# A change to a kernel

A Trainium2 kernel in raw Bass. Each change is traced through the code before it is run; then its result is given, and at the end why.

## The inputs

From the reference program:

~~~python
kernel_name = 'mk_gnn_preln_d4_gnn_r32_0d3510'
~~~

The reference program's inputs, by name, type and shape:

~~~text
x: float32 [3125, 128]
src: int32 [103125]
dst: int32 [103125]
edge_attr_16: float32 [103125, 16]
edge_weight: float32 [103125]
L0_gnn_W: float32 [128, 128]
L0_gnn_b: float32 [128]
L1_gnn_Wq: float32 [4, 128, 32]
L1_gnn_Wk: float32 [4, 128, 32]
L1_gnn_Wv: float32 [4, 128, 32]
L2_gnn_W_self: float32 [2, 128, 128]
L2_gnn_b_self: float32 [2, 128]
L2_gnn_W_neigh: float32 [2, 128, 128]
L2_gnn_b_neigh: float32 [2, 128]
L2_gnn_layer_bias: float32 [2, 128]
L2_gnn_W_agg: float32 [128, 128]
L2_gnn_b_agg: float32 [128]
L3_gnn_W: float32 [128, 128]
L3_gnn_edge_w: float32 [16, 128]
L3_gnn_b: float32 [128]
~~~

## The kernel

This version passes the check below. Parts that the changes do not touch are left out, as marked.

~~~python
from contextlib import ExitStack
from itertools import count
import concourse.bass as bass
from concourse import mybir
from concourse.alu_op_type import AluOpType as ALU
F32 = mybir.dt.float32
BF16 = mybir.dt.bfloat16
I32 = mybir.dt.int32
ACT = mybir.ActivationFunctionType
AX = mybir.AxisListType
N = 3125
E = 103125
D = 128
P = 125
TILES = N // P
WIN = 5
WINDOWS = N // WIN
WPT = P // WIN
# ... lines 19 to 33 left out
HEADS, HID = 4, 32
# ... lines 35 to 40 left out
COLS = 20
# ... lines 42 to 64 left out
def chained(eng, sem, start=0):
    done = [start]
    def link(ins):
        done[0] += 1
        ins.then_inc(sem, 1)
        eng.wait_ge(sem, done[0])
# ... lines 71 to 78 left out
def start_rows(eng, out, in_, done):
    eng.dma_start(out[0:EVEN], in_[0:EVEN]).then_inc(done, 16)
    eng.dma_start(out[EVEN:P], in_[EVEN:P]).then_inc(done, 16)
# ... lines 82 to 89 left out
def layer_norm(nc, dve, link, X, norm, var_ready, std_ready, inv_ready):
    stats, mv, rstd, lift = norm
    for s, (a, b) in enumerate(NORM_PARTS):
# ... lines 93 to 102 left out
def scale_rows(nc, act, X, H, norm, var_ready, std_ready, inv_ready, h_ready):
    stats, mv, rstd, lift = norm
    for s, (a, b) in enumerate(NORM_PARTS):
# ... lines 106 to 113 left out
def window_starts(nc, T, starts, X, ident, ones, iota, iota_tile, irregular, sort):
    JOINT, PIECES = 4, 9
    WIDE = TILES + 1
    PADDED = (CHUNKS + JOINT - 1) // JOINT * JOINT
    SIDE = JOINT * WIDE
    assert PADDED % (JOINT * PIECES) == 0 and WPT == TILES
    used = []
    with ExitStack() as c:
# ... lines 122 to 142 left out
        before = e(nc.sbuf_tensor(unique("before"), [TILES, TILES], F32))
        pairs = e(nc.sbuf_tensor(unique("pairs"), [SIDE, SIDE], F32))
# ... lines 145 to 147 left out
        first = e(nc.sbuf_tensor(unique("first"), [TILES, WPT], F32))
# ... lines 149 to 176 left out
        def vector(dve):
# ... lines 178 to 188 left out
            blocks = ident[0:SIDE, 0:SIDE].rearrange("p (j h) -> p j h", h=WIDE)
            link(nc.vector.tensor_reduce(fold[:], blocks.rearrange("p j h -> p h j"), axis=AX.X, op=ALU.add))
            link(nc.vector.tensor_reduce(same[:], blocks, axis=AX.X, op=ALU.add))
# ... lines 192 to 224 left out
            link(nc.vector.tensor_tensor(first[:], upto[:], hist[:], ALU.subtract))
            link(nc.vector.tensor_scalar(first[:], first[:], off_ps[:, 0:1], float(E - SEEN), ALU.add, ALU.min))
            link(nc.vector.tensor_copy(first_i[:], first[:]))
            marks["starts"] = count[0]
            link(nc.vector.tensor_scalar(end[:], upto[:], off_ps[:, 0:1], None, ALU.add))
            link(nc.vector.scalar_tensor_tensor(over[:], first[:], 1.0, end[:], ALU.mult, ALU.subtract))
# ... lines 231 to 237 left out
        def _(pe):
# ... lines 239 to 252 left out
            for k, n in enumerate((P, EGROUPS // EG, TILES)):
# ... lines 254 to 256 left out
        def _(sp):
# ... lines 258 to 260 left out
            with nc.allow_non_contiguous_dma(reason="an edge a row, and two of every edge group"):
# ... lines 262 to 265 left out
            with nc.allow_non_contiguous_dma(reason="runs of twenty edges, and one destination of every block"):
# ... lines 267 to 299 left out
def place_batches(nc, T, pool, sort, slots, first, end):
    fetch_batch(nc, T, sort, first)
    for b in range(first, end):
# ... lines 303 to 311 left out
def fetch_weights(sp, T, W, raw, parts, raw_in, rest_in):
    sources = (T["L0_gnn_W"], T["L2_gnn_W_self"][0], T["L2_gnn_W_self"][1], T["L2_gnn_W_neigh"][0],
               T["L2_gnn_W_neigh"][1], T["L2_gnn_W_agg"])
    for k, w in enumerate(sources):
        sp.dma_start(raw[:, k, :], w).then_inc(raw_in, 16)
    for k, name in enumerate(("Wq", "Wk", "Wv")):
# ... lines 318 to 321 left out
    for k, b in enumerate(rows):
        sp.dma_start(parts[0:1, 2 * k:2 * k + 2, :], b.rearrange("(o l) d -> o l d", o=1)).then_inc(rest_in, 16)
    for k, name in enumerate(("L0_gnn_b", "L2_gnn_b_agg", "L3_gnn_b")):
# ... lines 325 to 328 left out
        ins = nc.tensor.transpose(flipped[:, k // 4, (k % 4) * D:(k % 4 + 1) * D], raw[:, k, :], ident[:])
    ins.then_inc(turned, 1)
def keep_weights(nc, dve, W, parts, flipped, rest_in, turned, moved):
    dve.wait_ge(turned, 1)
    for k, name in enumerate(TURNED):
# ... lines 334 to 338 left out
def edge_slots(nc, T, W, starts, X, H, norm, ident, keys, w_parts, w_last16, w_last, steps, gathered, ones, irregular, sort, slots,
# ... lines 340 to 342 left out
    with ExitStack() as c:
# ... lines 344 to 346 left out
        rows = e(nc.sbuf_tensor(unique("rows"), [P, BLOCKS, KINDS - 1, SEEN], I32))
# ... lines 348 to 376 left out
        HALF = COLS // 2
# ... lines 378 to 384 left out
        nothing = e(nc.sbuf_tensor(unique("nothing"), [FULL, LISTS * SLOT], F32))
# ... lines 386 to 416 left out
        def _(pool):
# ... lines 418 to 433 left out
            for b in range(BLOCKS):
                for k, name in enumerate(("src", "dst", "edge_weight")):
# ... lines 436 to 441 left out
        def _(dve):
# ... lines 443 to 457 left out
            for b in range(SORT_BLOCKS):
                for k in range(2):
                    first, n = k * HALF, COLS - k * HALF
                    ins = nc.vector.tensor_tensor(alike[k][:, b].rearrange("p d (c e) -> p d c e", e=2),
                                                  list_of2[:, b, first:first + HALF].unsqueeze(2).broadcast_to([P, HALF, n // 2, 2]),
                                                  list_of[:, b, first:].rearrange("p (c e) -> p c e", e=2).unsqueeze(1)
# ... lines 464 to 553 left out
        def _(act):
            scale_rows(nc, act, X, H, norm, var_ready, std_ready, inv_ready, h_ready)
            for b in range(BLOCKS):
                for h in range(2):
                    act.wait_ge(turn_done, 2 * b + h + 1)
                    for k, out in enumerate((src_f, dst_in, weight)):
                        out = out[:].rearrange("p (w h) -> p h w", h=2)[:, h, b * P:(b + 1) * P]
                        nc.scalar.copy(out, turned[:, h, k * P:(k + 1) * P]).then_inc(copied, 1)
# ... lines 562 to 564 left out
            for k in range(2):
                if k:
                    act.wait_ge(rest_ready, 1)
                nc.scalar.copy(w_last16[:, :, k], tenth).then_inc(rounded, 1)
                nc.scalar.copy(w_parts[:, :, k], twice).then_inc(rounded, 1)
    return used
def adjacency(nc, T, counts, logs, weightsT, ident, keys, w_parts, w_last, steps, out_degree, in_parts, sort, slots, used_before):
    G = 2 * GRP
    ROUNDS = (TILES + 3) // 4
    after = [[0, 1], [2, 3], [4], [5], [6]]
# ... lines 575 to 577 left out
    DROPS = [[], [(2, 2)], [(2, 3)], [(1, 0)], [(1, 1)]]
    used = []
    with ExitStack() as c:
# ... lines 581 to 596 left out
        weighed = sem("pairs_weighed")
# ... lines 598 to 613 left out
        def known(t):
            return isinstance(t, int)
        def has(t):
            return not known(t) or t >= 0
# ... lines 618 to 642 left out
        def _(dve):
# ... lines 644 to 651 left out
            def tile(t, u):
                for q in range(NGRP):
                    b = (NGRP * u + q) % 2
                    if has(t - 1):
# ... lines 656 to 659 left out
                    if has(t - 1) or q >= 2:
# ... lines 661 to 663 left out
                    nc.vector.tensor_tensor(pair_weight[:, b, :, 0:WEIGHED].rearrange("p k g (a e) -> p k g a e", e=2),
                                            pair.unsqueeze(1).broadcast_to([P, 3, WEIGHED, FULL // 2, 2]),
                                            twice(w_parts, 3, WEIGHED, t, q).rearrange("p (k g) a e -> p k g a e", k=3),
                                            ALU.mult).then_inc(weighed, 1)
                    for back, p in DROPS[q]:
                        if has(t - back):
# ... lines 670 to 678 left out
        def _(pe):
# ... lines 680 to 695 left out
            def tile(t, u):
                for q in range(NGRP):
# ... lines 698 to 704 left out
                    pe.wait_ge(weighed, t * NGRP + (q + 1))
# ... lines 706 to 713 left out
                    if q == 0 and has(t - 2):
                        ins = sum_degrees(t - 2, u, b)
                    ins.then_inc(grouped, 1)
                    if has(t - 1):
# ... lines 718 to 725 left out
        def _(act):
# ... lines 727 to 729 left out
            def keep_degrees(t, b):
                nc.scalar.copy(row_of(degree_parts, t), built[b][0:P, SPARE:SPARE + TILES]).then_inc(summed, 1)
            def copy_round(t, u, r):
# ... lines 733 to 740 left out
                for p, (first, end) in enumerate(PIECES):
                    if r == first and has(t - 2):
                        act.wait_ge(log_stored[p][u], (t - u) * 16)
                nc.scalar.activation(log[:, u, here], flipped[0:P, b, 0:n], ACT.Ln, bias=tiny[:]).then_inc(straight, 1)
            def scale_last_pair(t, u, q):
                b = (NGRP * u + q) % 2
                act.wait_ge(made, t * NGRP + (q + 1))
                if has(t - 1) or q >= 2:
# ... lines 749 to 752 left out
            def tile(t, u):
                scale_last_pair(t, u, 0)
                act.wait_ge(free, t + 1)
                for q in range(NGRP):
# ... lines 757 to 762 left out
                    for c, out in enumerate((cT, wT)):
                        o = out[:, u, 0:N].rearrange("p (a w k) -> p w a k", w=WPT, k=WIN)[:, q * GRP:(q + 1) * GRP]
                        if c == 0 and q == 0 and has(t - 2):
                            keep_degrees(t - 2, b)
                        nc.scalar.copy(o, seen[:, :, c]).then_inc(copied, 1)
                    if has(t - 1):
# ... lines 769 to 777 left out
        def _(sp):
# ... lines 779 to 781 left out
            order = [(back, p) for each in DROPS for back, p in each]
# ... lines 783 to 796 left out
            def tile(t, u):
                if has(t - 2):
                    turned_landed(t - 2, u)
                if has(t - 1):
                    landed(t - 1, 1 - u)
                for back, p in order:
                    if has(t - back):
# ... lines 804 to 806 left out
                if has(t - 1):
# ... lines 808 to 813 left out
            for p, (first, end) in enumerate(PIECES):
# ... lines 815 to 823 left out
def general_adjacency(nc, T, counts, logs, weightsT, iota, iota_tile, out_degree, in_parts):
# ... lines 825 to 827 left out
    with ExitStack() as c:
# ... lines 829 to 863 left out
        with nc.Fori(0, TILES) as t:
            with nc.Fori(0, TILES) as a:
                with nc.Block() as block:
# ... lines 867 to 899 left out
                    def _(pe):
                        def step(k, first=False, last=False):
                            pe.wait_ge(made, k * 2 + 4)
                            for j in range(STEP):
                                edge = dict(start=first and j == 0, stop=last and j == STEP - 1)
# ... lines 905 to 907 left out
                        step(0, first=True)
# ... lines 909 to 917 left out
                    def _(sp):
                        sp.wait_ge(copied, 1)
                        sp.wait_ge(logged, 2)
                        with nc.allow_non_contiguous_dma(reason="a block of a wider array"):
                            for k, out in enumerate((logs, weightsT, counts)):
# ... lines 923 to 947 left out
def move_tiles(nc, act, XT, flipped, turned, moved, before):
    for r, a0, n in quads():
        act.wait_ge(turned, before + r + 1)
        nc.scalar.copy(XT[:, a0 * P:(a0 + n) * P], flipped[:, r % 2, 0:n * P]).then_inc(moved, 1)
def gcn_layer(nc, T, counts, X, H, W, ones, out_degree, sort, slots, used_before):
    BUFS = 5
    own = []
    with ExitStack() as c:
# ... lines 956 to 987 left out
        def _(act):
# ... lines 989 to 991 left out
            for k in range(7):
                n = min(512, N - 512 * k)
                if k % 2:
                    nc.scalar.copy(aggT[:, 512 * k:512 * k + n], agg[:, k, 0:n]).then_inc(agg_moved, 1)
# ... lines 996 to 1021 left out
        def _(pe):
            pe.sem_inc(used, BUFS)
            nc.tensor.matmul(last[:, 0:D], ones[0:1, 0:P], W["bias"][0:1, 0, :], start=True, stop=True).then_inc(bias_done, 1)
            def turn(i, first=False, last_turn=False):
                for u in range(BUFS):
                    pe.wait_ge(scaled_done, i * BUFS + (u + 1))
                    pe.wait_ge(loaded[u], i * 32 + 32)
                    for k in range(7):
                        n = min(512, N - 512 * k)
                        ins = nc.tensor.matmul(agg[:, k, 0:n], scaled[:, u, :], block_in[:, u, 512 * k:512 * k + n],
                                               start=(first and u == 0), stop=(last_turn and u == BUFS - 1))
                    ins.then_inc(used, 1)
            turn(0, first=True)
# ... lines 1035 to 1046 left out
def regular_gcn_layer(nc, T, counts, X, H, W, ones, out_degree, sort, slots, used_before):
    BUFS = 5
    own = []
    with ExitStack() as c:
# ... lines 1051 to 1085 left out
        def _(act):
# ... lines 1087 to 1089 left out
            for k in range(7):
                n = min(512, N - 512 * k)
                if k % 2:
                    nc.scalar.copy(aggT[:, 512 * k:512 * k + n], agg[:, k, 0:n]).then_inc(agg_moved, 1)
# ... lines 1094 to 1127 left out
        def _(pe):
            pe.sem_inc(used, BUFS)
            nc.tensor.matmul(last[:, 0:D], ones[0:1, 0:P], W["bias"][0:1, 0, :], start=True, stop=True).then_inc(bias_done, 1)
            def turn(i, first=False, last_turn=False):
                for u in range(BUFS):
                    pe.wait_ge(scaled_done, i * (5 * BUFS) + 5 * (u + 1))
                    pe.wait_ge(loaded[u], i * 32 + 32)
                    for j in range(3):
                        for k in range(7):
                            n = min(512, N - 512 * k)
                            ins = nc.tensor.matmul(agg[:, k, 0:n], parts[:, u, j, :], block_in[:, u, 512 * k:512 * k + n],
                                                   start=(first and u == 0 and j == 0),
                                                   stop=(last_turn and u == BUFS - 1 and j == 2))
                    ins.then_inc(used, 1)
            turn(0, first=True)
# ... lines 1143 to 1202 left out
def project(nc, HT, W, QT, keysT, V):
# ... lines 1204 to 1207 left out
    with ExitStack() as c:
# ... lines 1209 to 1242 left out
        def _(act):
# ... lines 1244 to 1246 left out
            for r, a0, m in quads():
                if r % 2:
                    act.wait_ge(v_ready, r + 1)
                    act.wait_ge(v_moved, r)
                    nc.scalar.copy(V[:, a0:a0 + m, :].rearrange("p a d -> p (a d)"), out[0:P, 2 + r % 2, 0:m * D]).then_inc(v_moved, 1)
# ... lines 1252 to 1267 left out
def fetch_last_layer(nc, T, sp, last):
    with nc.allow_non_contiguous_dma(reason="runs of five edges, and one destination of every group"):
# ... lines 1270 to 1275 left out
    for half in range(2):
        for k in range(2):
            at = half * SECOND_ROWS + k * SLOT
            sp.dma_start(last["quad_mix"][at:at + EDIM, k, :], T["L3_gnn_edge_w"]).then_inc(last["in"], 16)
LAST_LOADS = 3 + EG + 4 + 1
def attention(nc, T, logs, keysT, X, H, QT, V, ident, last):
    PW = 4 * P
    PIECE = 2 * PW
    PAIR = 2 * HID
    GROUPS = len(quads())
    LAST = GROUPS - 1
    PIECES = [(p, PIECE * p, min(PIECE, N - PIECE * p)) for p in range((N + PIECE - 1) // PIECE)]
    TAIL = PIECES[-1][2]
# ... lines 1289 to 1297 stand in the diff
    with ExitStack() as c:
        e = c.enter_context
        sem = recorded_semaphores(nc, e, used)
        log_in = e(nc.sbuf_tensor(unique("log_in"), [P, N], F32))
        key = e(nc.sbuf_tensor(unique("key"), [D, 2, 2, P], F32))
        extra = e(nc.sbuf_tensor(unique("score"), [P, 2 * HEADS - 1, N], F32))
        rows = [H[:].rearrange("p t d -> p (t d)")[:, 0:N]] + [extra[:, k] for k in range(2 * HEADS - 1)]
        score = [rows[HEADS * u:HEADS * (u + 1)] for u in range(2)]
        one_by_one = {(0, 0)}
        def both_heads(u, first):
            k = HEADS * u + first - 1
            return extra[:, k:k + 2]
        rise = e(nc.sbuf_tensor(unique("rise"), [P, 2, 2 * PIECE], F32))
        weighed = e(nc.sbuf_tensor(unique("weighed"), [P, RING, HEADS, P], F32))
        peaks = e(nc.sbuf_tensor(unique("peaks"), [P, 2, HEADS, 2, len(PIECES)], F32))
        tiny = e(nc.sbuf_tensor(unique("tiny"), [P, 1], F32))
        shift = e(nc.sbuf_tensor(unique("shift"), [P, 2, HEADS], F32))
        total = e(nc.sbuf_tensor(unique("total"), [P, 2, HEADS], F32))
        share = e(nc.sbuf_tensor(unique("share"), [P, HEADS], F32))
        mixed_copy = e(nc.sbuf_tensor(unique("mixed_copy"), [D, P], F32))
        raw = e(nc.psum_tensor(unique("raw"), [P, HEADS, 512], F32))
# ... lines 1319 to 1325 stand in the diff
        tensor_go = sem("tensor_go")
        scored = sem("scored")
        risen = sem("risen")
        summed = sem("logs_added")
        added = sem("rise_added")
        shifted = sem("shifted")
# ... lines 1332 to 1336 left out
        moved_act = sem("moved_by_act")
        moved_dve = sem("moved_by_dve")
        valued = sem("values_summed")
        mix_copied = sem("mix_copied")
        mix_turned = sem("mix_turned")
        norm_steps = sem("norm_steps")
        finished = sem("finished")
        block = e(nc.Block())
        def known(t):
# ... lines 1346 to 1357 stand in the diff
            with eng.Fori(1, TILES // 2) as i:
                body(i * 2, 0)
                body(i * 2 + 1, 1)
            body(TILES - 1, 0)
            body(TILES, 1)
            body(TILES + 1, 0)
        def wait_moved(eng, t, a):
            if a in BY_ACT:
                eng.wait_ge(moved_act, t * len(BY_ACT) + by_act[a + 1])
            else:
                eng.wait_ge(moved_dve, t * (TILES - len(BY_ACT)) + by_dve[a + 1])
        def wait_slot(eng, t, a):
            if a >= RING:
                eng.wait_ge(valued, t * TILES + (a - RING + 1))
            elif not (known(t) and t == 0):
                before = TILES - 1 if a == 0 else TILES - 1 - RING + a
                eng.wait_ge(valued, t * TILES + (before + 1 - TILES))
        @block.sync
        def _(sp):
# ... lines 1377 to 1390 left out
            with nc.allow_non_contiguous_dma(reason="a part of a wider row"):
# ... lines 1392 to 1395 left out
                def tile(t, u):
                    next_logs(t)
                    sp.wait_ge(scored, t * GROUPS + GROUPS)
# ... lines 1399 to 1406 left out
        def _(pe):
            def score_group(t, u, g):
                if g == 0:
                    pe.wait_ge(key_loaded[u], (t - u) * 32 + 64)
                if not (known(t) and t == 0 and g == 0):
                    pe.wait_ge(risen, t * (2 * GROUPS) + 2 * g)
                    pe.wait_ge(summed, t * SUMS + 2 * g)
                pe.sem_inc(tensor_go, 1)
                if g < LAST:
                    for i in range(2):
                        for j in range(2):
                            part = slice(j * PAIR + i * HID, j * PAIR + (i + 1) * HID)
                            ins = nc.tensor.matmul(raw[:, 2 * i + j, 0:PW], key[part, u, g % 2, :], QT[part, PW * g:PW * (g + 1)],
                                                   start=True, stop=True)
                else:
                    for h in range(HEADS):
# ... lines 1423 to 1468 stand in the diff
        def _(act):
# ... lines 1470 to 1479 stand in the diff
                                         raw[:, 2 * half:2 * half + 2, 0:n], ACT.Relu, scale=1.0 / SLOPE - 1.0).then_inc(risen, 1)
            def exp_head(t, u, k):
                h = (2, 3, 0, 1)[k]
                act.wait_ge(added, t * (2 * GROUPS) + (2 * (GROUPS - 1) + k // 2 + 1))
                if k == 0:
                    act.wait_ge(shifted, t + 1)
                    if not (known(t) and t == 0):
                        act.wait_ge(finished, t * 1)
                nc.scalar.activation(score[u][h], score[u][h], ACT.Exp, bias=shift[:, u, h:h + 1],
                                     accum_out=total[:, u, h:h + 1]).then_inc(exped, 1)
            def steepen(t, u):
                act.wait_ge(summed, t * SUMS + SUMS)
                nc.scalar.activation(peaks[:, u, :, 1, :], peaks[:, u, :, 0, :], ACT.Copy, scale=1.0 / SLOPE).then_inc(steepened, 1)
            def keep_positive(t, u):
                act.wait_ge(exped, t * HEADS + HEADS)
                nc.scalar.activation(total[:, u, :], total[:, u, :], ACT.Relu, bias=tiny[:]).then_inc(totalled, 1)
# ... lines 1496 to 1502 stand in the diff
                nc.scalar.copy(mixed_copy[:], mixedT).then_inc(mix_copied, 1)
            def tile(t, u):
                for g in range(GROUPS):
                    if has(t):
# ... lines 1507 to 1530 stand in the diff
                if not (known(t) and t < 2):
                    dve.wait_ge(turned, t * TILES + (min(8 * p + 8, TILES) - 2 * TILES))
# ... lines 1533 to 1538 stand in the diff
                    if g < LAST:
                        h = 2 * (g % 2) + k
                        halves = lambda x: x[:, at:at + w].rearrange("p (j n) -> p j n", j=2)
                        seen = raw[:, 2 * k:2 * k + 2, 0:PW]
                    else:
                        h = k
                        halves = lambda x: x[:, at:at + w]
                        seen = raw[:, h, 0:w]
                    nc.vector.tensor_tensor_reduce(out=halves(score[u][h]), in0=seen, in1=halves(log_in[:]), scale=1.0, scalar=FLOOR,
                                                   op0=ALU.add, op1=ALU.max, accum_out=peaks[:, u, h, 0, p:p + 1]).then_inc(summed, 1)
            def find_shift(t, u):
                dve.wait_ge(steepened, t + 1)
                if not (known(t) and t < 2):
                    dve.wait_ge(exped, t * HEADS - HEADS)
                nc.vector.tensor_reduce(shift[:, u, :], peaks[:, u].rearrange("p h s n -> p h (s n)"), axis=AX.X, op=ALU.max,
                                        negate=True).then_inc(shifted, 1)
# ... lines 1555 to 1561 stand in the diff
                dve.wait_ge(norm_steps, t + 1)
                dve.wait_ge(mix_turned, t + 2)
                own = row_of(X, t) if not known(t) else X[:, t, :]
                for h in range(HEADS):
                    head = slice(h * HID, (h + 1) * HID)
                    ins = nc.vector.scalar_tensor_tensor(own[:, head], mixed[:, head], share[:, h:h + 1], own[:, head], ALU.mult, ALU.add)
# ... lines 1568 to 1582 stand in the diff
            dve.sem_inc(finished, 1)
            all_tiles(dve, tile)
        @block.gpsimd
        def _(pool):
            def tile(t, u):
                for g in range(GROUPS):
# ... lines 1589 to 1596 stand in the diff
                            h = 2 * (g % 2) + 1 - k
                            nc.gpsimd.tensor_tensor(score[u][h][:, here], score[u][h][:, here],
                                                    rise[:, b, PIECE * (1 - k):PIECE * (2 - k)], ALU.add).then_inc(added, 1)
                            continue
                        pool.wait_ge(summed, t * SUMS + (2 * g + 2 * k + 2))
                        risen_pair = rise[:, b, TAIL * first:TAIL * (first + 2)].rearrange("p (k n) -> p k n", k=2)
                        if (u, first) in one_by_one:
                            nc.gpsimd.tensor_tensor(score[u][first][:, here], score[u][first][:, here], risen_pair[:, 0], ALU.add)
                            nc.gpsimd.tensor_tensor(score[u][first + 1][:, here], score[u][first + 1][:, here], risen_pair[:, 1],
                                                    ALU.add).then_inc(added, 1)
                        else:
                            pair = both_heads(u, first)[:, :, here]
                            nc.gpsimd.tensor_tensor(pair, pair, risen_pair, ALU.add).then_inc(added, 1)
# ... lines 1610 to 1630 left out
def fetch_weight_slice(sp, weightsT, ring, loaded, chunk, first, n):
# ... lines 1632 to 1634 left out
    start_rows(sp, ring[:, slot, 0:n, :], weightsT[first:first + n, :, cols].rearrange("t p c -> p t c"), loaded[slot])
def weighted_layers(nc, T, weightsT, ring, loaded, X, H, HT, Z, W, ones, per_node, ident, sort, slots):
    per = TILES // SLICE
    order = weight_groups()
    groups = [(step, t0, n) for step in range(2) for t0, n in order[step]]
    half = len(order[0])
# ... lines 1641 to 1643 left out
    for G, (step, t0, n) in enumerate(groups):
        mine = [(step, t, min(2, t0 + n - t)) for t in range(t0, t0 + n, 2)]
        pairs_of.append(range(len(pairs), len(pairs) + len(mine)))
        pairs += mine
    pairs_in_step = len(pairs) // 2
    place = [{t: k for k, (s, t, m) in enumerate(pairs) if s == step} for step in range(2)]
    with ExitStack() as c:
# ... lines 1651 to 1654 left out
        mixed = e(nc.sbuf_tensor(unique("mixed"), [P, 2, D], F32))
# ... lines 1656 to 1671 left out
        added = e(nc.semaphore(unique("rows_added")))
# ... lines 1673 to 1677 left out
        def _(sp):
            with nc.allow_non_contiguous_dma(reason="some columns of some tiles"):
                for G, (step, t0, n) in enumerate(groups):
                    if G < 2 or step == 1 and G - half < kept:
# ... lines 1682 to 1687 left out
        def _(act):
            for k, (step, t, m) in enumerate(pairs):
                act.wait_ge(turned, k + 1)
                nc.scalar.copy(HT[:, t * P:(t + m) * P], flipped[:, k % 2, 0:m * P]).then_inc(moved, 1)
        @block.vector
        def _(dve):
            link = chained(dve, row_steps)
            def total_group(G):
                step, t0, n = groups[G]
                dve.wait_ge(chunk_used, per * (G + 1))
                if step:
                    dve.wait_ge(moved, max(place[0][t] for t in range(t0, t0 + n, 2)) + 1)
                nc.vector.tensor_tensor(total[:, G % 2, 0:n * P], agg[:, G % 2, 0:n * P], HT[:, t0 * P:(t0 + n) * P],
                                        ALU.add).then_inc(totalled, 1)
            def make_rows(k):
# ... lines 1703 to 1707 left out
                for i in range(m):
                    ins = nc.vector.scalar_tensor_tensor(mixed[:, i, :], lin[:, k % 2, i, 0:D], per_node[:, t + i:t + i + 1],
                                                         self_part[:, i, :], ALU.mult, ALU.add)
                link(ins)
                nc.vector.scalar_tensor_tensor(into[:, t:t + m, :], mixed[:, 0:m, :], SLOPE, mixed[:, 0:m, :], ALU.mult,
                                               ALU.max).then_inc(rows_done, 1)
            def add_output(k):
                step, t, m = pairs[k]
                dve.wait_ge(multiplied, k - pairs_in_step + 1)
                nc.vector.tensor_tensor(X[:, t:t + m, :], X[:, t:t + m, :], out[:, 0:m, :], ALU.add).then_inc(added, 1)
# ... lines 1718 to 1730 left out
        def _(pe):
            for i, at in enumerate((3, 4, 1)):
                ins = nc.tensor.matmul(bias_ps[:, i, :], ones[0:1, 0:P], W["bias"][0:1, at, :], start=True, stop=True)
            ins.then_inc(bias_done, 1)
            def sum_slice(G, j):
# ... lines 1736 to 1741 left out
                if not (step and G - half < kept):
                    before = sum(1 for x in range(slot, chunk + 1, SLOTS2) if not half * per <= x < (half + kept) * per)
                    pe.wait_ge(loaded[slot], 32 * before)
                if step and G == half:
                    last = max(k for k, (s, t, m) in enumerate(pairs[:pairs_in_step])
# ... lines 1747 to 1777 left out
            def multiply_output(G):
                for k in pairs_of[G]:
                    step, t, m = pairs[k]
                    pe.wait_ge(moved, k + 1)
                    if k > pairs_in_step:
                        pe.wait_ge(added, k - pairs_in_step)
# ... lines 1784 to 1787 left out
            for G in range(len(groups) + 1):
                for j in range(per):
                    if G < len(groups):
                        sum_slice(G, j)
                    if G:
                        if j == 0:
                            apply_weights(G - 1)
                        elif j == 2:
                            turn_rows(G - 1)
                        elif j == 3 and groups[G - 1][0]:
                            multiply_output(G - 1)
def general_edges(nc, T, src_i, dst_i, dst_rel, attr, attrT, mix, index, gathered, message, acc, bias, ident,
                  iota, iota_tile, projected):
    with ExitStack() as c:
# ... lines 1802 to 1816 left out
        with nc.Fori(0, TILES) as t:
            with nc.Block() as block:
# ... lines 1819 to 1834 left out
                def _(pe):
                    pe.sem_inc(reduced, 1)
                    def group(g, first=False, last=False):
# ... lines 1838 to 1846 left out
                        for k in range(EG):
                            ins = nc.tensor.matmul(sums[:], message[:, 0, k, :], hot[:, k, :], start=first and k == 0,
                                                   stop=last and k == EG - 1)
                        ins.then_inc(reduced, 1)
                    group(0, first=True)
# ... lines 1852 to 1877 left out
def edge_layer(nc, T, X, HT, W, ones, ident, iota, iota_tile, irregular, projected, block_base, slots, last):
# ... lines 1879 to 1892 left out
    with ExitStack() as c:
        e = c.enter_context
        rows = e(nc.sbuf_tensor(unique("xw_rows"), [P, TILES, D], F32))
# ... lines 1896 to 1914 left out
        def load_block(sp, b):
            u = b % BLOCK_BUFFERS
            by_half = slots[b].rearrange("r (j l x) w -> r j l (x w)", l=2, x=2)
            for half in range(2):
                at = half * SECOND_ROWS
                sp.dma_start(pay[:, u, :, at:at + 2 * SLOT], by_half[:, :, half, :]).then_inc(slots_in[u], 16)
# ... lines 1921 to 1927 left out
        with ExitStack() as c1:
# ... lines 1929 to 1950 left out
            def _(pool):
# ... lines 1952 to 1958 left out
                for half in range(2):
                    nc.gpsimd.affine_select(out=ramp[:, 2 * half:2 * half + 2], in_=ramp[:, 2 * half:2 * half + 2],
                                            compare_op=ALU.not_equal, fill=1.0, base=-EDIM - half * SECOND_ROWS,
# ... lines 1962 to 2001 left out
            def _(act):
                for r, a0, n in quads():
                    act.wait_ge(multiplied, r + 1)
                    nc.scalar.copy(rows[:, a0:a0 + n, :].rearrange("p a d -> p (a d)"), lin[:, r % 2, 0:n * D]).then_inc(copied, 1)
                def round_list(r):
                    _, s0, n = fours[r]
                    act.wait_ge(listed, r + 1)
                    nc.scalar.copy(table[:, s0:s0 + n, 0, :], strided[:, r % 2, 0:n * D].rearrange("p (s d) -> p s d", d=D)
                                   ).then_inc(rounded, 1)
                def round_rest(r):
                    _, s0, n = fours[r]
                    act.wait_ge(left, 2 * r if r else 1)
                    nc.scalar.copy(table[:, s0:s0 + n, 1, :], rest[:, r % 3, 0:n, :]).then_inc(rounded, 1)
# ... lines 2015 to 2046 left out
        with ExitStack() as c2:
# ... lines 2048 to 2061 left out
            HALF = EG * D // 2
# ... lines 2063 to 2072 left out
            added = e(nc.semaphore(unique("sums_added")))
# ... lines 2074 to 2088 left out
            def _(sp):
# ... lines 2090 to 2104 left out
                with nc.allow_non_contiguous_dma(reason="runs of five edges"):
# ... lines 2106 to 2116 left out
            def _(act):
                def keep_slots(r):
# ... lines 2119 to 2121 left out
                    nc.scalar.copy(pay_t16[:, r % 2, :], tr_ps[:, 0:FULL]).then_inc(s_kept, 1)
                    nc.scalar.copy(pay_t[:, r % 2, :], tr_ps[:, 0:FULL]).then_inc(s_kept, 1)
                def copy_mixed(r):
                    act.wait_ge(s_mixed, r + 1)
                    need(act, s_sent, r - 1)
                    nc.scalar.copy(edge_mix[:, r % 2, :].rearrange("p (l n) -> p l n", l=2), mixed_ps[:, :, 0:2 * D]
                                   ).then_inc(s_copied, 1)
                def keep_attributes(g):
                    act.wait_ge(turned, g + 1)
                    need(act, factored, g - 1)
                    nc.scalar.copy(attrT[:, g % 2, :], flat).then_inc(kept, 1)
# ... lines 2133 to 2143 left out
            def _(pe):
# ... lines 2145 to 2158 left out
                def mix_attributes(r):
                    need(pe, s_copied, r)
                    for half in range(2):
                        rows = slice(half * SECOND_ROWS, half * SECOND_ROWS + 2 * SLOT)
                        ins = nc.tensor.matmul(mixed_ps[:, half, 0:2 * D], pay_t[rows, r % 2, :],
# ... lines 2164 to 2190 left out
                def factors(g):
                    pe.wait_ge(kept, g + 1)
                    need(pe, made, g)
                    need(pe, added, g)
# ... lines 2195 to 2227 left out
            def _(dve):
# ... lines 2229 to 2260 left out
                def add_item(g):
                    base = dve.value_load(base_i[0:1, FIRST + g:FIRST + g + 1], min_val=0, max_val=N - 1)
                    dve.wait_ge(reduced, g + 1)
                    need(dve, added, g)
                    need(dve, s_added, blocks_added[0])
                    nc.vector.tensor_tensor(acc[:, bass.ds(base, SPAN)], acc[:, bass.ds(base, SPAN)], sums, ALU.add).then_inc(added, 1)
                    items_added[0] += 1
                def add_block(b):
# ... lines 2269 to 2271 left out
                    need(dve, added, items_added[0])
# ... lines 2273 to 2295 left out
        with ExitStack() as c3:
            e = c3.enter_context
            back = e(nc.psum_tensor(unique("back"), [P, 2, 512], F32))
            turned = e(nc.semaphore(unique("acc_turned")))
            added = e(nc.semaphore(unique("acc_added")))
# ... lines 2301 to 2303 left out
            def _(pe):
                for r, a0, n in quads():
                    if r >= 2:
                        pe.wait_ge(added, r - 1)
# ... lines 2308 to 2311 left out
            def _(dve):
                for r, a0, n in quads():
                    dve.wait_ge(turned, r + 1)
                    part = X[:, a0:a0 + n, :].rearrange("p a d -> p (a d)")
                    nc.vector.tensor_tensor(part, part, back[:, r % 2, 0:n * D], ALU.add).then_inc(added, 1)
            @block.sync
            def _(sp):
                out = T["out"].rearrange("(t p) f -> p t f", p=P)
                for r, a0, n in quads():
                    sp.wait_ge(added, r + 1)
                    start_rows(sp, out[:, a0:a0 + n, :], X[:, a0:a0 + n, :], stored)
                sp.wait_ge(stored, 32 * len(quads()))
def program(nc, T):
# ... lines 2325 to 2337 left out
    with ExitStack() as whole:
# ... lines 2339 to 2398 left out
        with sb("HT", [D, LISTS * DEPTH]) as HT:
            with ExitStack() as steps:
# ... lines 2401 to 2404 left out
                def first_weights(sp):
                    with nc.allow_non_contiguous_dma(reason="some columns of some tiles"):
# ... lines 2407 to 2431 left out
~~~

## The check

Each version is built for the chip and then run in the instruction-level simulator with its race detector on. The run must end, and the outputs must be finite and agree with the reference within bounds. A version can fail by a data race, a semaphore race, a deadlock, NaN or inf, wrong values, a read of memory that it has not written, or a refusal by the build. The simulator fills memory that was never written with NaN and refuses most reads of bytes that still belong to an earlier tile.

## Change 1, to the kernel above

~~~diff
--- before.py
+++ after.py
@@ -1289,9 +1289,16 @@
     SUMS = 2 * LAST + HEADS
     assert LAST == 2 * (len(PIECES) - 1) and TAIL == P
     RING = 6
-    VALUES = ((12, 13, 14, 15), (16, 17, 18), (19, 20, 21), (22, 23, 24), (0, 1, 2, 3), (4, 5, 6, 7), (8, 9, 10, 11))
-    LATE = 4
-    BY_ACT = (0, 2, 3, 4, 6, 7, 8, 10, 11)
+    TURNS_OLD = ((8, 9, 10, 11), (12, 13, 14, 15), (16, 17, 18, 19), (20, 21, 22, 23), (24,), (), ())
+    TURNS_NEW = ((), (), (), (), (0, 1, 2), (3, 4, 5), (6, 7))
+    SUMS_OLD = ((3, 4, 5, 6, 7), (8, 9, 10, 11, 12), (13, 14, 15), (16, 17, 18, 19, 20), (21, 22, 23, 24), (), ())
+    SUMS_NEW = ((), (), (), (), (), (0, 1, 2), ())
+    MIX_STEP = LAST
+    MIX_AFTER = 6
+    COPY_STEP = 4
+    SWAPPED = LAST - 1
+    BETWEEN = 5
+    BY_ACT = (0, 4, 5, 7)
     by_act = [sum(1 for x in BY_ACT if x < a) for a in range(TILES + 1)]
     by_dve = [a - by_act[a] for a in range(TILES + 1)]
     used = []
@@ -1319,7 +1326,9 @@
         probsT = e(nc.psum_tensor(unique("probsT"), [P, 3, 512], F32))
         values_ps = e(nc.psum_tensor(unique("mixed_values"), [D, 512], F32))
         mixedT = values_ps[:, 0:P]
-        mixed = probsT[:, 0, 0:D]
+        bank_turn = lambda a: a if a <= MIX_AFTER else a + 1
+        before_in_bank = {bank_turn(a): a for a in range(TILES)}
+        mixed = probsT[:, (MIX_AFTER + 1) % 3, 0:D]
         key_loaded = [sem(f"key_loaded{u}") for u in range(2)]
         log_loaded = [sem(f"log_loaded{p}") for p in range(len(PIECES))]
         vector_go = sem("vector_go")
@@ -1346,12 +1355,8 @@
             return isinstance(t, int)
         def has(t):
             return not known(t) or 0 <= t < TILES
-        def values_of(t, g):
-            if g < LATE:
-                return (t - 2, VALUES[g]) if has(t - 2) else (t, ())
-            return (t - 1, VALUES[g]) if has(t - 1) else (t, ())
-        def values_before(t, g):
-            return values_of(t, g - 1) if g else values_of(t - 1, GROUPS - 1)
+        def blocks(old, new, t, u, g):
+            return ([(t - 2, u, a) for a in old[g] if has(t - 2)] + [(t - 1, 1 - u, a) for a in new[g] if has(t - 1)])
         def all_tiles(eng, body):
             body(0, 0)
             body(1, 1)
@@ -1423,46 +1428,51 @@
                         head = slice(h * HID, (h + 1) * HID)
                         ins = nc.tensor.matmul(raw[:, h, 0:TAIL], key[head, u, h // 2, :], QT[head, PW * g:N], start=True, stop=True)
                 ins.then_inc(scored, 1)
+            def wait_bank(t, place):
+                if place == MIX_AFTER + 4:
+                    pe.wait_ge(finished, t + 1)
+                    wait_moved(pe, t, before_in_bank[place - 6])
+                elif place >= 3:
+                    wait_moved(pe, t, before_in_bank[place - 3])
+                elif not (known(t) and t == 0):
+                    wait_moved(pe, t - 1, (23, 24, 22)[place])
             def turn_probs(t, u, a):
                 if a == 0:
                     pe.wait_ge(exped, t * HEADS + HEADS)
-                if a >= 3:
-                    wait_moved(pe, t, a - 3)
-                elif not (known(t) and t == 0):
-                    wait_moved(pe, t - 1, (24, 22, 23)[a])
-                if a == 6 and not (known(t) and t == 0):
-                    pe.wait_ge(finished, t + 1)
-                b = a % 3
+                place = bank_turn(a)
+                wait_bank(t, place)
                 for h in range(HEADS):
-                    ins = nc.tensor.transpose(probsT[:, b, h * P:(h + 1) * P], score[u][h][:, a * P:(a + 1) * P],
+                    ins = nc.tensor.transpose(probsT[:, place % 3, h * P:(h + 1) * P], score[u][h][:, a * P:(a + 1) * P],
                                               ident[0:P, 0:P])
                 ins.then_inc(turned, 1)
             def sum_values(t, a):
                 wait_moved(pe, t, a)
+                if a == 0 and not (known(t) and t == 0):
+                    pe.wait_ge(mix_copied, t * 1)
                 for h in range(HEADS):
                     ins = nc.tensor.matmul(mixedT[h * HID:(h + 1) * HID], V[:, a, h * HID:(h + 1) * HID],
                                            weighed[:, a % RING, h, :], start=(a == 0), stop=(a == TILES - 1))
                 ins.then_inc(valued, 1)
             def turn_mixed(t):
                 if has(t + 1):
-                    wait_moved(pe, t + 1, 3)
+                    wait_bank(t + 1, MIX_AFTER + 1)
                 pe.wait_ge(mix_copied, t + 1)
                 nc.tensor.transpose(mixed, mixed_copy[:], ident[:]).then_inc(mix_turned, 1)
             def tile(t, u):
                 for g in range(GROUPS):
-                    if g == LATE + 1 and has(t - 2):
-                        turn_mixed(t - 2)
                     if has(t):
                         score_group(t, u, g)
-                    of, now = values_of(t, g)
-                    of_u = u if g < LATE else 1 - u
-                    was, done = values_before(t, g)
-                    for a in now[:2]:
-                        turn_probs(of, of_u, a)
-                    for a in done:
-                        sum_values(was, a)
-                    for a in now[2:]:
-                        turn_probs(of, of_u, a)
+                    turns = blocks(TURNS_OLD, TURNS_NEW, t, u, g)
+                    for of, of_u, a in turns:
+                        if a <= MIX_AFTER or g != MIX_STEP:
+                            turn_probs(of, of_u, a)
+                    if g == MIX_STEP and has(t - 2):
+                        turn_mixed(t - 2)
+                    for of, of_u, a in turns:
+                        if a > MIX_AFTER and g == MIX_STEP:
+                            turn_probs(of, of_u, a)
+                    for of, _, a in blocks(SUMS_OLD, SUMS_NEW, t, u, g):
+                        sum_values(of, a)
             pe.sem_inc(mix_turned, 1)
             all_tiles(pe, tile)
         @block.scalar
@@ -1470,10 +1480,13 @@
             def raise_group(t, u, g):
                 b = (GROUPS * u + g) % 2
                 act.wait_ge(scored, t * GROUPS + (g + 1))
-                if not (known(t) and t == 0 and g < 2):
-                    act.wait_ge(added, t * (2 * GROUPS) + 2 * (g - 1))
                 n = PW if g < LAST else TAIL
                 for half in range(2):
+                    if not (known(t) and t == 0 and g < 2):
+                        if g == 0:
+                            act.wait_ge(added, t * (2 * GROUPS) + (half - 3))
+                        elif half == 0:
+                            act.wait_ge(added, t * (2 * GROUPS) + 2 * (g - 1))
                     if half == 1:
                         act.wait_ge(summed, t * SUMS + 2 * g + (1 if g < LAST else 2))
                     nc.scalar.activation(rise[:, b, 2 * n * half:2 * n * (half + 1)].rearrange("p (k n) -> p k n", k=2),
@@ -1496,7 +1509,7 @@
             def move_probs(t, u, a):
                 act.wait_ge(turned, t * TILES + (a + 1))
                 wait_slot(act, t, a)
-                nc.scalar.copy(weighed[:, a % RING].rearrange("p h d -> p (h d)"), probsT[:, a % 3, 0:PW]).then_inc(moved_act, 1)
+                nc.scalar.copy(weighed[:, a % RING].rearrange("p h d -> p (h d)"), probsT[:, bank_turn(a) % 3, 0:PW]).then_inc(moved_act, 1)
             def copy_mixed(t):
                 act.wait_ge(valued, t * TILES + TILES)
                 act.wait_ge(mix_turned, t + 1)
@@ -1507,24 +1520,20 @@
                         raise_group(t, u, g)
                         if g == LAST:
                             steepen(t, u)
-                    of, now = values_of(t, g)
-                    of_u = u if g < LATE else 1 - u
-                    mine = [a for a in now if a in BY_ACT]
-                    for a in mine[:1]:
-                        move_probs(of, of_u, a)
-                    if g == LATE and has(t - 2):
+                    for of, of_u, a in blocks(TURNS_OLD, TURNS_NEW, t, u, g):
+                        if a in BY_ACT:
+                            move_probs(of, of_u, a)
+                    if g == COPY_STEP and has(t - 2):
                         copy_mixed(t - 2)
                     if g < HEADS and has(t - 1):
                         exp_head(t - 1, 1 - u, g)
                     if g == HEADS and has(t - 1):
                         keep_positive(t - 1, 1 - u)
-                    for a in mine[1:]:
-                        move_probs(of, of_u, a)
             act.wait_ge(tiny_made, 1)
             all_tiles(act, tile)
         @block.vector
         def _(dve):
-            def add_logs(t, u, g):
+            def add_logs(t, u, g, between):
                 p, at, w = PIECES[g // 2]
                 dve.wait_ge(scored, t * GROUPS + (g + 1))
                 dve.wait_ge(log_loaded[p], t * 32 + 32)
@@ -1533,6 +1542,9 @@
                 dve.sem_inc(vector_go, 1)
                 order = (1, 0) if g < LAST else (2, 3, 0, 1)
                 for k in order:
+                    if k == order[1]:
+                        for of, of_u, a in between:
+                            move_probs(of, of_u, a)
                     if k == 0:
                         dve.wait_ge(risen, t * (2 * GROUPS) + (2 * g + 1))
                         dve.sem_inc(vector_go, 1)
@@ -1555,7 +1567,7 @@
             def move_probs(t, u, a):
                 dve.wait_ge(turned, t * TILES + (a + 1))
                 wait_slot(dve, t, a)
-                nc.vector.tensor_copy(weighed[:, a % RING].rearrange("p h d -> p (h d)"), probsT[:, a % 3, 0:PW]).then_inc(moved_dve, 1)
+                nc.vector.tensor_copy(weighed[:, a % RING].rearrange("p h d -> p (h d)"), probsT[:, bank_turn(a) % 3, 0:PW]).then_inc(moved_dve, 1)
             def finish(t, u):
                 dve.wait_ge(totalled, t + 1)
                 nc.vector.reciprocal(share[:], total[:, u, :]).then_inc(norm_steps, 1)
@@ -1568,15 +1580,14 @@
                 ins.then_inc(finished, 1)
             def tile(t, u):
                 for g in range(GROUPS):
-                    if g == LATE + 1 and has(t - 2):
+                    mine = [move for move in blocks(TURNS_OLD, TURNS_NEW, t, u, g) if move[2] not in BY_ACT]
+                    between = mine[:1] if has(t) and g < BETWEEN else []
+                    if has(t):
+                        add_logs(t, u, g, between)
+                    for of, of_u, a in mine[len(between):]:
+                        move_probs(of, of_u, a)
+                    if g == MIX_STEP and has(t - 2):
                         finish(t - 2, u)
-                    if has(t):
-                        add_logs(t, u, g)
-                    of, now = values_of(t, g)
-                    of_u = u if g < LATE else 1 - u
-                    for a in now:
-                        if a not in BY_ACT:
-                            move_probs(of, of_u, a)
                     if g == LAST and has(t):
                         find_shift(t, u)
             nc.vector.memset(tiny[:], TINY).then_inc(tiny_made, 1)
@@ -1589,8 +1600,8 @@
                     b = (GROUPS * u + g) % 2
                     p, at, w = PIECES[g // 2]
                     here = slice(at, at + w)
-                    for k, first in enumerate((2, 0)):
-                        if k == 0:
+                    for at_once, (k, first) in enumerate(((0, 2), (1, 0)) if g != SWAPPED else ((1, 0), (0, 2))):
+                        if at_once == 0:
                             pool.wait_ge(risen, t * (2 * GROUPS) + (2 * g + 2))
                         if g < LAST:
                             pool.wait_ge(summed, t * SUMS + (2 * g + k + 1))
~~~

### Trace

1. Hunks in order.
 - Constants: `VALUES`/`LATE` give way to `TURNS_OLD/NEW`, `SUMS_OLD/NEW`, `MIX_STEP`=6, `MIX_AFTER`=6, `COPY_STEP`=4, `SWAPPED`=5, `BETWEEN`=5; `BY_ACT` shrinks to (0,4,5,7).
 - `bank_turn`, `before_in_bank`; `mixed` moves to `probsT` bank 1.
 - `blocks` replaces `values_of`/`values_before`.
 - PE: `wait_bank`, new tile order, a `mix_copied` wait in `sum_values`.
 - ACT: `added` waits split by half at g=0; moves and copy re-placed.
 - DVE: one move goes between the two log sums; `finish` moves after the moves at g=6.
 - Pool: halves swapped at g=5.

2. Sizes. TILES=25, PW=500, PIECE=1000, four pieces, GROUPS=7, LAST=6, SUMS=16. At body t the old tile is s=t-2 and the new one n=t-1. The new tile's turns are 0-2, 3-5, 6-7 at g=4,5,6; as old it gets 8-11, 12-15, 16-19, 20-23, 24 at g=0..4. That is 0..24 once each, in order. Sums are 0-2 at g=5, then 3-7, 8-12, 13-15, 16-20, 21-24: also complete and in order, so `start=(a == 0)` and `stop` fall correctly.

3. Do the three banks rotate safely? Places are 0..6 for blocks 0..6, 7 for the mix, 8..25 for blocks 7..24; bank is place%3. Place 9 waits for block 6, place 11 for block 7, place 12 for block 8. Place 10 follows the mix (place 7): `pe.wait_ge(finished, t + 1)`. `finished` starts at 1 and is s+2 after finish(s), so t+1 means finish(t-1), the tile whose mix sits there. For the next tile, place 0 (bank 0) follows place 24, block 23; place 1 follows 25, block 24; place 2 follows 23, block 22. `(23, 24, 22)[place]` matches. Tile 0 has no mix: value 1 is met by the initial increment, and block 4 is awaited too.

4. Does the mix stand at place 7? At g=6 the PE turns 6, then `turn_mixed(t - 2)`, then 7. It waits for block 4 of t-1, the last user of bank 1. For s=24 `has(25)` is false, but `mix_copied` follows `valued` 25 blocks, each behind `wait_moved`; bank 1's block 24 has been read. Readers use `bank_turn(a) % 3`, the same bank. No two engines meet in one bank here, which the Trainium skill's PSUM page calls a reported collision.

5. Is `values_ps` overwritten early? `sum_values(n, 0)` is at g=5; the copy of s is on ACT at g=4. `pe.wait_ge(mix_copied, t * 1)` with t=n asks n copies, that is tiles 0..s. Exactly covered. Tile 0 skips it with nothing before. `mixed_copy` is rewritten only after `mix_turned >= s+1`, meaning turn_mixed(s-1), counting the initial increment.

6. Can PE, DVE and ACT lock over ring and banks? Ring slots: block a needs sum a-6; blocks 0..5 need old blocks 24, 19..23. Middle trip:
 - g0: T8 needs move 6 (g6 before, sum 0 at g5). T11 needs move 8. DVE does it as `between`, after the k=1 sum, which needs `scored` for g0, issued earlier, and sum 2, done. Sums 3-7 need moves already made. Moves 9-11 need sums 3-5, just issued.
 - g1: T15 needs move 12, between, needing sum 6 (g0). Moves 13-15 need sums 7-9.
 - g2: T19 needs move 16, needing sum 10 (g1). Move 19 needs sum 13 (g2).
 - g3: T23 needs move 20, needing sum 14 (g2).
 - g4: T24 needs move 21 (sum 15); new 0 needs move 23 and `exped`, given by ACT at g0-3; new 1 needs move 24, between at g4, needing sum 18. Then sums 21-24 run; ACT's move 0 needs sum 24, then `copy_mixed` needs the same.
 - g5: T3..T5 need moves 0,1,2; moves 3,4,5 need sums 21,22,23.
 - g6: T6 needs move 3, mix needs move 4, T7 move 5; moves 6,7 need sums 0,1.
 No step waits on something behind itself.

7. Does the early move delay a needed sum? After k=1 DVE moves, then waits `risen` 2g+1, ACT half 0, which needs only `scored` and `added`. ACT half 1 waits for `summed` 2g+1, from k=1. PE's score g+1 waits for both. The between move's turn comes after score g on the PE and before anything needing k=0. At g=6 `between` is empty, so order[1]=3 is harmless.

8. Does add_logs overwrite scores still to be turned? The `turned` wait asks min(8p+8,25) blocks of t-2. g0 needs 0-7 (previous g6); g2 needs 0-15 (g1); g4 needs 0-23 (g3); g6 needs all (g4). Each is issued before that group's score, so the wait both protects and ends.

9. Rise buffer. Group 0 of t reuses the buffer of group 5 of t-1. Pool at g=5 now runs k=1 first, reading `rise[0:1000]`, raising `added` to 14t-3; k=0 reads 1000:2000, raising it to 14t-2. ACT half 0 waits 14t-3, half 1 waits 14t-2. Correct pairing. Other g keep 14t+2(g-1) before half 0. Pool's k=1 first waits `summed` 2g+2, DVE's second sum; `risen` 2g+2 covers both halves. Group 6 is not swapped, so the heads (2,3)-first `added` waits of `exp_head` hold.

10. Counts. DVE moves 21 blocks per tile, order 24 of s, then 1,2 of n at g4, 3, 6, then 8 on; ACT 0,4,5,7. Both match `by_dve`/`by_act` cumulative counts. Each semaphore has one incrementing engine.

11. Finish moved to g=6: `exp_head(t')` waits `finished` ≥ t', i.e. finish(t'-2), done at g6 of body t', while exp runs at body t'+1. `total` is safe. find_shift follows; `steepen` on ACT does not await finish.

12. Ends. t=0 has empty lists; t=1 turns tile 0 from g4. t=25 has no logs but moves 8 at g0; t=26 copies at g4, mixes and finishes at g6. Fori covers 2..23, symbolic forms use the existing expressions.

13. Left-out sp lines and semaphore declarations were not judged; nothing printed changes their counts. The riskiest access is the mix in rotating bank 1, closed by `pe.wait_ge(finished, t + 1)` at place 10 and by `wait_bank(t + 1, MIX_AFTER + 1)`. The schedule walks to its end with every reuse covered; the forecast is a pass.

Verdict before the run: it passes the check (chance of passing: 88 in 100).

### Result

The version passed the check. It also gave the right result on a Trainium2 chip.

## Why change 1 passed

A near version failed with a data race:

~~~text
PsumBankConflict: PSUM bank conflict (core 0): PE WRITE(probsT_292) and the earlier Activation READ(probsT_292) both use PSUM bank 5, partitions 0-31, and nothing orders them: the earlier instruction is Activation instruction #1141 and engine PE is only synchronized with Activation instructions through #1139.
Prior Instruction I-8682 : ACT TensorCopy wait:S[values_summed_314]>=2 out=[dt.float32@weighed_284_set+500:[[3000, 125], [1, 500]]] in=[dt.float32@probsT_292_set+512:[[1536, 125], [1, 500]]]  update:S[moved_by_act_312]++1
[cut]
~~~

From that version to this one:

~~~diff
--- before.py
+++ after.py
@@ -1510,5 +1510,5 @@
                 act.wait_ge(turned, t * TILES + (a + 1))
                 wait_slot(act, t, a)
-                nc.scalar.copy(weighed[:, a % RING].rearrange("p h d -> p (h d)"), probsT[:, a % 3, 0:PW]).then_inc(moved_act, 1)
+                nc.scalar.copy(weighed[:, a % RING].rearrange("p h d -> p (h d)"), probsT[:, bank_turn(a) % 3, 0:PW]).then_inc(moved_act, 1)
             def copy_mixed(t):
                 act.wait_ge(valued, t * TILES + TILES)
@@ -1568,5 +1568,5 @@
                 dve.wait_ge(turned, t * TILES + (a + 1))
                 wait_slot(dve, t, a)
-                nc.vector.tensor_copy(weighed[:, a % RING].rearrange("p h d -> p (h d)"), probsT[:, a % 3, 0:PW]).then_inc(moved_dve, 1)
+                nc.vector.tensor_copy(weighed[:, a % RING].rearrange("p h d -> p (h d)"), probsT[:, bank_turn(a) % 3, 0:PW]).then_inc(moved_dve, 1)
             def finish(t, u):
                 dve.wait_ge(totalled, t + 1)
~~~

The riskiest place is the shifted bank order. The PE writes block a into `probsT[:, place % 3, ...]` with `place = bank_turn(a)`, so every block past `MIX_AFTER = 6` sits one bank further on, and the mix has place 7. Both movers must read that same bank, and `probsT[:, bank_turn(a) % 3, 0:PW]` in the ACT and DVE copies does so.

The near version read `a % 3`. In the message, `weighed_284_set+500` is ring slot 1, `probsT_292_set+512` is index 1, and `values_summed_314]>=2` fits `a - RING + 1` for tile 0. That is ACT's move of block 7, whose data the PE put at place 8, index 2. The PE write is likely block 9 at place 10, index 1: its waits are `finished` and block 4's move, and neither covers block 7. The message says PE is synchronized with Activation "through #1139" while the read is #1141. Wrong values would be expected as well; not run that far.

The deciding rule comes from the message, and the Trainium skill's PSUM page agrees: two engines' accesses to one bank and quadrant must be ordered. With matching indices, `wait_bank` waits for the block that last used the bank, or for `finished` after the mix.

The trace in hindsight. The forecast was right. Steps 3 and 4 decided it: places and banks recount correctly, `(23, 24, 22)[place]` matches blocks 23, 24 and 22, and step 4 names the reading side, "Readers use `bank_turn(a) % 3`", the very expression whose absence failed in the near version. Step 10's "Each semaphore has one incrementing engine" rests partly on left-out lines, such as those of the sync engine, which step 13 concedes. The pass settles that doubt for the checker, and the right result on the chip is separate evidence for the run there.

To carry over. When a change shifts the rotation of PSUM banks to fit in an extra user, check that every reader on every engine uses the writer's new index, and that each bank's reuse wait names the block which now last occupied it.
